# A change to a kernel

A Trainium2 kernel in raw Bass. Each change is traced through the code before it is run; then its result is given, and at the end why.

## The inputs

From the reference program:

~~~python
kernel_name = 'mk_adaln_d1_jaxref_r8_327db2'
_drawn_inputs = setup_inputs
def setup_inputs(seed: int=0):
    np.random.seed(seed)
    _w = jnp.asarray
    def _L0_attn_setup():
        import jax, jax.numpy as jnp
        import numpy as np
        N_HEADS = 16
        PALACE_PERIOD = 8
        def _palace_mask(T, inter_palace_weight):
            idx = jnp.arange(T) % PALACE_PERIOD
            intra = idx[:, None] == idx[None, :]
            w = jax.nn.sigmoid(inter_palace_weight)
            return jnp.where(intra, jnp.float32(1.0), w)
        key = jax.random.key(seed)
        B, T, D = (2, 256, 128)
        x = jax.random.normal(key, (B, T, D), dtype=jnp.float32)
        inter_palace_weight = jnp.array(0.1, dtype=jnp.float32)
        return {'x': x, 'inter_palace_weight': inter_palace_weight}
    _L0_attn_in = _L0_attn_setup()
    def _L0_ffn_setup():
        import jax, jax.numpy as jnp
        import numpy as np
        B, L, D = (2, 256, 128)
        E = 15
        H = D * 1
        K = 3
        T = 1.0
        key = jax.random.key(seed)
        ks = jax.random.split(key, 12)
        s = 0.02
        return {'x': jax.random.normal(ks[0], (B, L, D), dtype=jnp.float32), 'router_W': jax.random.normal(ks[1], (D, E), dtype=jnp.float32) * s, 'router_b': jnp.zeros((E,), dtype=jnp.float32), 'sW1': jax.random.normal(ks[2], (D, H), dtype=jnp.float32) * s, 'sb1': jnp.zeros((H,), dtype=jnp.float32), 'sW2': jax.random.normal(ks[3], (H, D), dtype=jnp.float32) * s, 'sb2': jnp.zeros((D,), dtype=jnp.float32), 'eW1': jax.random.normal(ks[4], (E, D, H), dtype=jnp.float32) * s, 'eb1': jnp.zeros((E, H), dtype=jnp.float32), 'eW2': jax.random.normal(ks[5], (E, H, D), dtype=jnp.float32) * s, 'eb2': jnp.zeros((E, D), dtype=jnp.float32)}
    _L0_ffn_in = _L0_ffn_setup()
    _L0_c = _w((lambda *s: np.random.randn(*s).astype(np.float32) * 0.05)(2, 128))
    _L0_wmod = _w((lambda *s: np.random.randn(*s).astype(np.float32) * 0.05)(128, 6 * 128) * 128 ** (-0.5))
    _d = {'L0_attn_x': _L0_attn_in['x'], 'L0_attn_inter_palace_weight': _L0_attn_in['inter_palace_weight'], 'L0_ffn_router_W': _L0_ffn_in['router_W'], 'L0_ffn_router_b': _L0_ffn_in['router_b'], 'L0_ffn_sW1': _L0_ffn_in['sW1'], 'L0_ffn_sb1': _L0_ffn_in['sb1'], 'L0_ffn_sW2': _L0_ffn_in['sW2'], 'L0_ffn_sb2': _L0_ffn_in['sb2'], 'L0_ffn_eW1': _L0_ffn_in['eW1'], 'L0_ffn_eb1': _L0_ffn_in['eb1'], 'L0_ffn_eW2': _L0_ffn_in['eW2'], 'L0_ffn_eb2': _L0_ffn_in['eb2'], 'L0_c': _L0_c, 'L0_wmod': _L0_wmod}
    _x0 = _d['L0_attn_x']
    _d['L0_attn_x'] = jax.random.normal(jax.random.fold_in(jax.random.key(seed), 1), (2, 1024, 128), dtype=_x0.dtype)
    del _x0
    return _d
def setup_inputs(seed=0):
    import zlib
    import numpy as np
    out = dict(_drawn_inputs(seed))
    spreads = {'L0_ffn_router_b': (0.0, 0.8),
     'L0_ffn_sb1': (0.0, 0.8),
     'L0_ffn_sb2': (0.0, 0.287),
     'L0_ffn_eb1': (0.0, 0.8),
     'L0_ffn_eb2': (0.0, 0.8)}
    factors = {'L0_ffn_router_W': 8.0,
     'L0_ffn_sW1': 7.359,
     'L0_ffn_sW2': 5.814,
     'L0_ffn_eW1': 8.0,
     'L0_ffn_eW2': 8.0}
    for name, (base, spread) in spreads.items():
        noise = np.random.default_rng([zlib.crc32(name.encode()), seed]).standard_normal(out[name].shape)
        drawn = base * np.exp(spread * noise) if base else spread * noise
        out[name] = jnp.asarray(drawn.astype(out[name].dtype))
    for name, factor in factors.items():
        out[name] = (out[name] * factor).astype(out[name].dtype)
    return out
~~~

## The kernel

This version passes the check below. Parts that the changes do not touch are left out, as marked.

~~~python
from contextlib import ExitStack
import concourse.bass as bass
from concourse import mybir
F32 = mybir.dt.float32
F32R = mybir.dt.float32r
BF16 = mybir.dt.bfloat16
I32 = mybir.dt.int32
U32 = mybir.dt.uint32
ALU = mybir.AluOpType
ACT = mybir.ActivationFunctionType
AX = mybir.AxisListType
RMAX = bass.bass_isa.ReduceOp.max
B, T, D = 2, 1024, 128
H, HD = 16, 8
C = 8
M = T // C
E, K = 15, 3
NT = B * T
TILES = B * C
HG = B * H
G = 4
EPS = 1e-5
SCALE = HD ** -0.5
SAFE_EXPONENT = 60.0
ROUNDING = 1.001
PARTS = 3
ROWS = PARTS * PARTS * HD
KROWS = ROWS + PARTS
NG = HG // G
KEY_LOADS, QUERY_LOADS, SHIFT_LOADS = PARTS, 1, 2
STEPS = 2 * C
ITERS = HG // G // 2
SEC = G * C + 1
BODY = 2 * SEC
OUT_AT = 6
H2T_AT, LOGIT_AT, CWT_AT = 12, 20, SEC + 18
SLOTS = 3
CH = 512
HALVES = T // CH
FCH = T // CH
FALL = FCH * (E + 1)
UPB = 3
WARM_UP = 10
RING = 6
def adaln_block(nc, x, ipw, router_w, router_b, sw1, sb1, sw2, sb2, ew1, eb1, ew2, eb2, cvec, wmod, out,
                force_exact=True):
    ctx = ExitStack()
    with ctx:
        def sb(name, shape, dt=F32):
            return ctx.enter_context(nc.sbuf_tensor(name, shape, dt))
        def ps(name, shape):
            return ctx.enter_context(nc.psum_tensor(name, shape, F32))
        def sem(name):
            return ctx.enter_context(nc.semaphore(name))
# ... lines 55 to 58 left out
        part = sb("part", [128, B, PARTS, 2, T], BF16)
# ... lines 60 to 110 left out
        cwT = free[0:E, 3 * T:5 * T].rearrange("e (b t) -> e b t", b=B)
        w1_raw, w1_hi = free[:, 0:(E + 1) * D], free[:, (E + 1) * D:2 * (E + 1) * D]
        w2_raw, w2_hi = free[:, 2 * (E + 1) * D:3 * (E + 1) * D], (hT_hi[1], hT_lo[1])
        hid = prob[0][:].rearrange("p q (a t) -> p (q a) t", t=CH)
        gat = prob[1][:].rearrange("p q (a t) -> p (q a) t", t=CH)
        with ExitStack() as operands:
            def operand(name, shape):
                return operands.enter_context(nc.sbuf_tensor(name, shape, BF16))
# ... lines 119 to 132 left out
        key_d = nc.dram_tensor("key_d", (NG, PARTS, HD, G, T), BF16, kind="Internal").ap()
        qry_d = nc.dram_tensor("qry_d", (NG, PARTS, HD, G, 2, T), BF16, kind="Internal").ap()
        shift_d = nc.dram_tensor("shift_d", (PARTS, HG, T), BF16, kind="Internal").ap()
        w2_d = nc.dram_tensor("w2_d", (E + 1, D, 2, D), F32, kind="Internal").ap()
        w1_d = nc.dram_tensor("w1_d", (E + 1, D, 2, D), F32, kind="Internal").ap()
        cw_d = nc.dram_tensor("cw_d", (B, E, T), F32, kind="Internal").ap()
# ... lines 139 to 175 left out
        val_ok = [sem("val_ok0"), sem("val_ok1")]
        filled = sem("filled")
        exp_done = sem("exp_done")
        pv_done = sem("pv_done")
# ... lines 180 to 188 left out
        cwT_ok = sem("cwT_ok")
        cw_wr = sem("cw_wr")
        raw_ld = sem("raw_ld")
        split_ok = sem("split_ok")
        split_wr = sem("split_wr")
        ld_ws1 = sem("ld_ws1")
        ld_ws2 = sem("ld_ws2")
# ... lines 196 to 215 left out
        def uses(last=False, first=False):
            extra = {H2T_AT: "h2T", LOGIT_AT: "logit", CWT_AT: "cwT"} if last else {}
            told = []
            for j in range(2):
                section = [("score", j, u // G, u % G) for u in range(G * C)]
                section.insert(OUT_AT, ("none" if first and j == 0 else "turn", j, 0, 0))
                told += section
            for at in sorted(extra):
                told.insert(at, (extra[at], 0, 0, 0))
            return told
        FIRST, MIDDLE, LAST = uses(first=True), uses(), uses(last=True)
        def fill_count(it, r, body):
            return BODY * it - (0 if body is FIRST else 1) + sum(u[0] != "none" for u in body[:r + 1])
        def exp_count(it, units):
            return G * STEPS * it + units
        def pv_count(it, step, half):
            return HALVES * STEPS * it - HALVES + HALVES * step + half + 1
        def evac_count(it, j, half):
            return 2 * HALVES * it - HALVES + HALVES * j + half + 1
        def norm_count(it, j):
            return 2 * it + j
        def chunk(b, m, q):
            return FALL * b + FCH * m + q
        def place(b, k):
            return FCH * ((k + b) % 3)
        def exact_wanted(eng):
            eng.wait_ge(flag_ok, 1)
            return eng.value_load(flag[0:1, 0:1], min_val=0, max_val=1)
        OPND_LOADS = KEY_LOADS + QUERY_LOADS + SHIFT_LOADS
        PART_WRITES = 2 * PARTS
        def write_part(eng, b, p, lo, hi, signal):
            n = HALVES * b + HALVES - 1
            if b == 0:
                eng.wait_ge(cut_v, 3 * n + p + 1)
                eng.wait_ge(cut_a, (3, 4, 4)[p])
            else:
                eng.wait_ge(cut_v, 3 * n + (2, 3, 3)[p])
            if p == PARTS - 1:
                eng.wait_ge(cut_p[b], HALVES)
            src = part[32 * lo:32 * hi, b, p]
            lo, hi = NG // B * b + lo, NG // B * b + hi
            eng.dma_start(key_d[lo:hi, p].rearrange("n d q t -> n (d q) t"), src[:, 0]).then_inc(signal, 16)
            eng.dma_start(qry_d[lo:hi, p].rearrange("n d q s t -> n (d q) (s t)"),
                          src.rearrange("f s t -> f (s t)")).then_inc(signal, 16)
        def write_shift(eng):
            eng.dma_start(shift_d.rearrange("p (b h) (c m) -> p b (h c) m", b=B, c=C).rearrange("p b q m -> q p b m"),
                          spart[:].rearrange("q p (b m) -> q p b m", b=B)).then_inc(shift_wr, 16)
        def in_groups(row):
            return row.rearrange("p (n q d) -> p n d q", q=G, d=HD)
        def grouped(row):
            return row.rearrange("p (n d q) -> p n d q", q=G, d=HD)
        def over_classes(row):
            return row.unsqueeze(1).broadcast_to((128, C, D))
        def cols(b):
            return slice(b * D, (b + 1) * D)
        def experts(eng, b, lo, hi, work):
            if hi - lo > 1:
                with eng.Fori(lo, hi) as i:
                    for k in range(3):
                        work(i, k)
            else:
                for k in range(3):
                    work(lo, k)
        @block.sync
        def _(sp):
            with nc.allow_non_contiguous_dma(reason="small transposed vectors"):
                sp.dma_start(cT[:], cvec.rearrange("b d -> d b")).then_inc(ld_c, 16)
                sp.dma_start(x_sb[:, :, cols(0)], x[0].rearrange("(m c) d -> m c d", c=C)).then_inc(ld_x[0], 16)
# ... lines 284 to 292 left out
            def load_key_part(dst, n, a, signal):
                at = HD * PARTS * a
                src = key_d[bass.ds(n, 1), a].rearrange("n d q t -> n d (q t)")
                sp.dma_start(dst[at:at + PARTS * HD].rearrange("k q t -> k (q t)"),
                             src.broadcast_to((PARTS, HD, G * T))).then_inc(signal, 16)
            def load_keys(dst, n, signal):
                for a in range(PARTS):
                    load_key_part(dst, n, a, signal)
            def load_queries(dst, n, signal, lo=0, hi=G):
                src = qry_d[bass.ds(n, 1)].rearrange("n p d q s t -> n (p d) (q s t)")
                sp.dma_start(dst[0:ROWS, lo:hi].rearrange("k q s t -> k (q s t)"),
                             src[:, :, 2 * T * lo:2 * T * hi].broadcast_to((PARTS, PARTS * HD, (hi - lo) * 2 * T))
                             ).then_inc(signal, 16)
            def load_shift(n, j, signal):
                for s in range(2):
                    sp.dma_start(qry[j][ROWS:KROWS, :, s], shift_d[:, bass.ds(G * n, G)]).then_inc(signal, 16)
            def load_group(it, j):
                n = 2 * it + j
                load_shift(n, j, opnd[j])
                load_keys(keys[j], n, opnd[j])
                load_queries(qry[j], n, opnd[j])
            for p in range(PARTS):
                write_part(sp, 0, p, 0, 1, first_wr[p])
            def wait_first_parts(n):
                for p in range(n):
                    sp.wait_ge(first_wr[p], 32)
            exact = exact_wanted(sp)
            with sp.If(exact > 0):
                sp.sem_inc(rest_go, 1)
                wait_first_parts(PARTS)
                for b in range(B):
                    sp.wait_ge(part_wr[b], 16 * PART_WRITES)
                with sp.Fori(0, NG) as n:
                    sp.wait_ge(ex_max, G * C * n + C)
                    load_keys(keys[0], n, ex_ld)
                    load_queries(qry[0], n, ex_ld)
                sp.wait_ge(ex_max, C * HG + C)
                sp.wait_ge(shift_wr, 16)
                sp.wait_ge(spart_ok, 2)
                write_shift(sp)
                sp.wait_ge(shift_wr, 32)
            sp.wait_ge(consts, 5)
            for p in range(PARTS):
                sp.wait_ge(first_wr[p], 32)
                load_key_part(keys[0], 0, p, opnd[0])
            load_queries(qry[0], 0, first_q[0], 0, G // 2)
            sp.wait_ge(shift_wr, 16)
            load_shift(0, 0, opnd[0])
            load_queries(qry[0], 0, first_q[1], G // 2, G)
            sp.sem_inc(rest_go, 1)
            sp.wait_ge(part_wr[0], 16 * PART_WRITES)
            load_group(0, 1)
            def load_first_layer(e, k):
                sp.dma_start(w1[k][:], w1_d[e]).then_inc(w1_ld[k], 16)
                sp.dma_start(b1[k][:], eb1[e].rearrange("(h o) -> h o", o=1)).then_inc(w1_ld[k], 16)
            def load_second_layer(b, e, k):
                if b:
                    sp.dma_start(w2s[k][:], w2_d[e]).then_inc(w2_ld[k], 16)
                else:
                    sp.dma_start(w2[k][:], ew2[e]).then_inc(w2_ld[k], 16)
            for k in range(3):
                load_second_layer(0, k, k)
            sp.wait_ge(part_wr[1], 16 * PART_WRITES)
            sp.dma_start(w1_raw[:, 0:E * D].rearrange("d (e h) -> d e h", e=E), ew1.rearrange("e d h -> d e h")
                         ).then_inc(raw_ld, 16)
            sp.dma_start(w1_raw[:, E * D:], sw1).then_inc(raw_ld, 16)
            sp.dma_start(w2_raw[:, 0:E * D].rearrange("d (e h) -> d e h", e=E), ew2.rearrange("e d h -> d e h")
                         ).then_inc(raw_ld, 16)
            sp.dma_start(w2_raw[:, E * D:], sw2).then_inc(raw_ld, 16)
            sp.wait_ge(split_ok, 2)
            for s, w in enumerate((w1_hi, w1_raw)):
                sp.dma_start(w1_d[:, :, s].rearrange("e d h -> d e h"), w.rearrange("d (e h) -> d e h", h=D)
                             ).then_inc(split_wr, 16)
            sp.wait_ge(split_ok, 2 + HALVES + 1)
            sp.dma_start(w2_d[:, :, 1].rearrange("e d h -> d e h"), w2_raw.rearrange("d (e h) -> d e h", h=D)
                         ).then_inc(split_wr, 16)
            for half, w in enumerate(w2_hi):
                e = (E + 1) // 2 * half
                sp.dma_start(w2_d[e:e + (E + 1) // 2, :, 0].rearrange("e d h -> d e h"),
                             w[:].bitcast(F32).rearrange("d (e h) -> d e h", h=D)).then_inc(split_wr, 16)
            sp.wait_ge(split_wr, 16 * 5)
            sp.dma_start(ws1[:], w1_d[E]).then_inc(ld_ws1, 16)
            for k in range(3):
                load_first_layer(k, k)
            with sp.Fori(1, ITERS) as it:
                for j in range(2):
                    sp.wait_ge(filled, BODY * it + SEC * (j + 1) - 1 - BODY)
                    load_group(it, j)
            def load_row(b, e, k):
                sp.dma_start(cwb[k], cw_d[b, bass.ds(e, 1), :].broadcast_to((128, T))).then_inc(row_ld[k], 16)
            def load_expert(b, i, k, first=False):
                before = chunk(0, E - 2 + k, FCH - 1) if first else chunk(b, 3 * i + k - 2, FCH - 1)
                if not (first and k == 0):
                    sp.wait_ge(hid_ok, UPB + before + 1)
                    load_first_layer(3 * i + k, k)
                sp.wait_ge(gat_ok, RING + before + 1)
                load_row(b, 3 * i + k, k)
                sp.wait_ge(l2_done, RING + before + 1)
                load_second_layer(b, 3 * i + k, k)
            for b in range(B):
                if b:
                    sp.wait_ge(filled, BODY * ITERS + 3)
                    sp.dma_start(ws2s[:], w2_d[E]).then_inc(ld_ws2, 16)
                    sp.wait_ge(hid_ok, UPB + chunk(0, E - 2, FCH - 1) + 1)
                    load_first_layer(0, 0)
                sp.wait_ge(cwT_ok, b + 1)
                sp.dma_start(cw_d[b], cwT[:, b]).then_inc(cw_wr, 16)
                sp.wait_ge(cw_wr, 16 * b + 16)
                for k in range(3):
                    if b:
                        load_expert(b, 0, k, first=True)
                    else:
                        load_row(b, k, k)
                with sp.Fori(1, E // 3) as i:
                    for k in range(3):
                        load_expert(b, i, k)
            out_v = out.rearrange("b (m c) d -> b m c d", c=C)
            for b in range(B):
                for half in range(HALVES):
                    lo, hi = half * C // HALVES, (half + 1) * C // HALVES
                    sp.wait_ge(y_ok, HALVES * b + half + 1)
                    sp.dma_start(out_v[b, :, lo:hi], h_sb[:, lo:hi, cols(b)]).then_inc(out_wr, 16)
            sp.wait_ge(out_wr, 16 * B * HALVES)
        @block.gpsimd
        def _(pool):
            pool.sem_inc(gat_ok, RING)
            nc.gpsimd.memset(ones[:], 1.0).then_inc(consts, 1)
            nc.gpsimd.memset(ident[:], 0.0).then_inc(pool_seq, 1)
            pool.wait_ge(pool_seq, 1)
            nc.gpsimd.affine_select(out=ident[:], in_=ident[:], compare_op=ALU.not_equal, fill=1.0, base=0,
                                    pattern=[[-1, 128]], channel_multiplier=1).then_inc(consts, 1)
            nc.gpsimd.iota(iota[:], [[1, E]], base=0, channel_multiplier=0,
                           allow_small_or_imprecise_dtypes=True).then_inc(consts, 1)
            for j in range(2):
                nc.gpsimd.memset(val[j][:], 0.0).then_inc(pool_seq, 1)
            pool.wait_ge(pool_seq, 3)
            for j in range(2):
                last = nc.gpsimd.memset(val[j][:, :, :, HD:HD + 1], 1.0)
            last.then_inc(consts, 1)
            for j in range(2):
                last = nc.gpsimd.memset(keys[j][:], 1.0)
            last.then_inc(consts, 1)
            def copy_values(it, j):
                at = 2 * G * HD * it + G * HD * j
                nc.gpsimd.tensor_copy(val[j][:, :, :, 0:HD],
                                      h_sb[:, :, bass.ds(at, G * HD)].rearrange("m c (d q) -> m c q d", q=G)
                                      ).then_inc(val_ok[j], 1)
            def modulate(b):
                pool.wait_ge(hT_mm, HALVES * (b + 1))
                h_b = h_sb[:, :, cols(b)]
                if b == 0:
                    third_part(0)
                nc.gpsimd.tensor_tensor(h_b, h_b, over_classes(mod[:, 1, cols(b)]), ALU.mult).then_inc(hmod_ok, 1)
                if b == 0:
                    third_part(1)
                pool.wait_ge(hmod_ok, 2 * b + 1)
                nc.gpsimd.tensor_tensor(h_b, h_b, over_classes(mod[:, 0, cols(b)]), ALU.add).then_inc(hmod_ok, 1)
            def third_part(half):
                at = slice(half * CH, (half + 1) * CH)
                pool.wait_ge(cut_a, 2 * half + 2)
                nc.gpsimd.tensor_tensor(part[:, 0, 2, 1, at], rem[:, 1, at], part[:, 0, 1, 1, at],
                                        ALU.subtract).then_inc(cut_p[0], 1)
            pool.wait_ge(ca1_ok, 1)
            modulate(0)
            pool.wait_ge(consts, 5)
            pool.wait_ge(hmod_ok, 2)
            for j in range(2):
                copy_values(0, j)
            pool.wait_ge(rest_go, 1)
            for p in range(PARTS):
                write_part(pool, 0, p, 1, NG // B, part_wr[0])
            modulate(1)
            for p in range(PARTS):
                write_part(pool, 1, p, 0, NG // B, part_wr[1])
            pool.wait_ge(hmod_ok, 4)
            with pool.Fori(1, ITERS) as it:
                for j in range(2):
                    pool.wait_ge(pv_done, pv_count(it, -C if j == 0 else 0, HALVES - 1))
                    copy_values(it, j)
            for q in range(FCH):
                at = place(0, -1) + q
                pool.wait_ge(hid_ok, UPB + q + 1)
                nc.gpsimd.tensor_tensor(gat[:, at], hid[:, at], ones[:, 0:1].broadcast_to((128, CH)),
                                        ALU.mult).then_inc(gat_ok, 1)
            def weight(i, k):
                pool.wait_ge(row_ld[k], 16 * (i + 1))
                for q in range(FCH):
                    n, at = chunk(0, 3 * i + k + 1, q), place(0, k) + q
                    pool.wait_ge(hid_ok, UPB + n + 1)
                    pool.wait_ge(l2_done, n + 1)
                    nc.gpsimd.tensor_tensor(gat[:, at], hid[:, at], cwb[k][:, q * CH:(q + 1) * CH],
                                            ALU.mult).then_inc(gat_ok, 1)
            experts(pool, 0, 0, E // 3, weight)
            def low_part(m, at):
                pool.wait_ge(ghi_ok, FCH * m + 1)
                nc.gpsimd.tensor_tensor(gat_lo[:, at], gat[:, at], gat_hi[:, at].bitcast(F32),
                                        ALU.subtract).then_inc(glo_ok[0], 1)
            low_part(0, place(1, -1))
            experts(pool, 1, 0, E // 3, lambda i, k: low_part(3 * i + k + 1, place(1, k)))
        @block.scalar
        def _(act):
            act.sem_inc(hid_ok, UPB)
            act.wait_ge(ld_c, 32)
            nc.scalar.activation(sil[:, 0], cT[:], ACT.Exp, scale=-1.0).then_inc(act_exp, 1)
            nc.scalar.activation(wcol[:, 1:2], wcol[:, 0:1], ACT.Exp, scale=-1.0).then_inc(act_exp, 1)
            act.wait_ge(ld_wm, 16)
            nc.scalar.activation(grouped(wmp[:]), in_groups(wm[:, 0:2 * D]), ACT.Copy).then_inc(wmp_ok, 1)
            act.wait_ge(consts, 2)
            act.wait_ge(silu_ok, 1)
            for b in range(B):
                nc.scalar.activation(silb[:, b], ones[:], ACT.Copy, scale=sil[:, 3, b:b + 1]).then_inc(silb_ok, 1)
            act.wait_ge(mod_mm, 1)
            nc.scalar.activation(modT[:].rearrange("p k b -> p (k b)"), slot[2][:, CH:CH + 3 * B],
                                 ACT.Copy).then_inc(mod_ok, 1)
            nc.scalar.activation(mod[:, 0:2], acc[:, 0:CH], ACT.Copy).then_inc(mod_ok, 1)
            act.wait_ge(mod_mm, 2)
            nc.scalar.activation(mod[:, 2:4], acc[:, CH:T], ACT.Copy).then_inc(mod_ok, 1)
            nc.scalar.activation(mod[:, 4], slot[2][:, 0:B * D], ACT.Copy).then_inc(mod_ok, 1)
            act.wait_ge(aff_ok, 1)
            for b in range(B):
                for half in range(HALVES):
                    act.wait_ge(hT_mm, HALVES * b + half + 1)
                    at = slice(half * CH, (half + 1) * CH)
                    nc.scalar.activation(hT[:, b * T + half * CH:b * T + (half + 1) * CH], z_slot[b][:, at],
                                         ACT.Identity, bias=modT[:, 0, b:b + 1], scale=aff[:, 0, b:b + 1]
                                         ).then_inc(hT_ok, 1)
                    if b == 0:
                        nc.scalar.activation(hw[:, at], z_slot[b][:, at], ACT.Identity, bias=aff[:, 2, b:b + 1],
                                             scale=aff[:, 1, b:b + 1]).then_inc(hw_ok, 1)
                        act.wait_ge(hw_ok, half + 1)
                        nc.scalar.activation(part[:, b, 0, 1, at], hw[:, at], ACT.Copy).then_inc(cut_a, 1)
                        act.wait_ge(rem_ok, half + 1)
                        nc.scalar.activation(part[:, b, 1, 1, at], rem[:, 1, at], ACT.Copy).then_inc(cut_a, 1)
                if b == 0:
                    act.wait_ge(reach_ok, 1)
                    nc.scalar.activation(spart[:], spart1[:].unsqueeze(2).broadcast_to((128, PARTS, B * 128)),
                                         ACT.Copy).then_inc(spart_ok, 1)
                    act.wait_ge(spart_ok, 1)
                    write_shift(act)
            def h2_to_sbuf(b, src):
                nc.scalar.activation(hT[:, b * T:(b + 1) * T], src[:], ACT.Copy).then_inc(h2T_ok, 1)
            def exp_logits(b):
                act.wait_ge(lsub, b + 1)
                nc.scalar.activation(lg[:, b, 1], lg[:, b, 0], ACT.Exp).then_inc(lexp, 1)
            def weights_to_sbuf(b, src):
                nc.scalar.activation(cwT[:, b], src[0:E, :], ACT.Copy).then_inc(cwT_ok, 1)
            def exps(it, body):
                for r, (kind, j, c, q) in enumerate(body):
                    if kind in ("none", "turn", "logit"):
                        continue
                    act.wait_ge(filled, fill_count(it, r, body))
                    if kind == "h2T":
                        h2_to_sbuf(0, slot[r % SLOTS])
                    elif kind == "cwT":
                        weights_to_sbuf(0, slot[r % SLOTS])
                    else:
                        step = C * j + c
                        if q == 0 and not (body is FIRST and step < 2):
                            act.wait_ge(pv_done, pv_count(it, step - 1, HALVES - 1))
                        nc.scalar.activation(prob[c % 2][:, q, :], slot[r % SLOTS][:], ACT.Exp,
                                             scale=SCALE).then_inc(exp_done, 1)
                    if body is LAST and r == LOGIT_AT + 4:
                        exp_logits(0)
            exps(0, FIRST)
            with act.Fori(1, ITERS - 1) as it:
                exps(it, MIDDLE)
            exps(ITERS - 1, LAST)
            def hidden(b, m, at, bias):
                for q in range(FCH):
                    n = chunk(b, m, q)
                    act.wait_ge(l1_done, n + 1)
                    act.wait_ge(gat_ok, n + 1)
                    nc.scalar.activation(hid[:, at + q], up_bank[(at + q) % UPB], ACT.Relu,
                                         bias=bias).then_inc(hid_ok, 1)
            def gated(b):
                for q in range(FCH):
                    act.wait_ge(l2_done, RING + chunk(b, E, q) + 1)
                    nc.scalar.activation(hT[:, b * T + q * CH:b * T + (q + 1) * CH], sums[b][:, q * CH:(q + 1) * CH],
                                         ACT.Identity, bias=gbT[:, 3, b:b + 1], scale=gbT[:, 2, b:b + 1]
                                         ).then_inc(ffT_ok, 1)
            def to_f32r(b, i, k):
                act.wait_ge(w1_ld[k], 32 * (E // 3 * b + i + 1))
                nc.scalar.activation(w1r[k][:], w1[k][:], ACT.Copy).then_inc(w1_ok, 1)
            def routed(b, i, k):
                hidden(b, 3 * i + k + 1, place(b, k), b1[k][:])
                if b:
                    second_to_f32r(i, k)
                to_f32r(b, i + (k + 2) // 3, (k + 2) % 3)
            def second_to_f32r(i, k):
                act.wait_ge(w2_ld[k], 16 * (E // 3 + i + 1))
                nc.scalar.activation(w2r[k][:], w2s[k][:], ACT.Copy).then_inc(w2_ok, 1)
            act.wait_ge(ld_ws1, 16)
            nc.scalar.activation(ws1r[:], ws1[:], ACT.Copy).then_inc(ws1_ok, 1)
            to_f32r(0, 0, 0)
            to_f32r(0, 0, 1)
            hidden(0, 0, place(0, -1), bs1[:])
            def routed0(i, k):
                routed(0, i, k)
            experts(act, 0, 0, 2, routed0)
            routed0(2, 0)
            act.wait_ge(h2T_mm, 1)
            h2_to_sbuf(1, slot[2])
            routed0(2, 1)
            routed0(2, 2)
            routed0(3, 0)
            exp_logits(1)
            routed0(3, 1)
            routed0(3, 2)
            routed0(4, 0)
            act.wait_ge(cwT_mm, 1)
            weights_to_sbuf(1, slot[2])
            routed0(4, 1)
            routed0(4, 2)
            act.wait_ge(ld_ws2, 16)
            nc.scalar.activation(ws2r[:], ws2s[:], ACT.Copy).then_inc(w2_ok, 1)
            hidden(1, 0, place(1, -1), bs1[:])
# ... lines 609 to 611 left out
            routed(1, 0, 2)
            experts(act, 1, 1, E // 3 - 1, lambda i, k: routed(1, i, k))
            routed(1, E // 3 - 1, 0)
            for k in range(1, 3):
# ... lines 616 to 619 left out
        def _(dve):
            seq = [0]
            v = nc.vector
            def link(ins):
                seq[0] += 1
                ins.then_inc(dve_seq, 1)
                dve.wait_ge(dve_seq, seq[0])
# ... lines 627 to 630 left out
            def moments(src, b, lo=0, hi=C):
                for c in range(lo, hi):
                    last = v.bn_stats(stats[:, b, c], src[:, c, cols(b)])
                return last
            def statistics(b):
                for c in range(C):
                    last = v.bn_aggr(mv[:, b, c], stats[:, b, c])
                link(last)
                var, y, t = rstd[:, b, 0], rstd[:, b, 1], rstd[:, b, 2]
                link(v.tensor_scalar(var, mv[:, b, :, 1], EPS, None, ALU.add))
                link(v.tensor_scalar(rint[:, b, 0], var.bitcast(I32), 1, None, ALU.logical_shift_right))
                link(v.tensor_scalar(rint[:, b, 1], rint[:, b, 0], -1.0, float(0x5F3759DF), ALU.mult, ALU.add))
                for guess in (rint[:, b, 1].bitcast(F32), y, y):
                    link(v.tensor_tensor(t, guess, guess, ALU.mult))
                    link(v.scalar_tensor_tensor(t, t, -0.5, var, ALU.mult, ALU.mult))
                    link(v.scalar_tensor_tensor(y, t, 1.5, guess, ALU.add, ALU.mult))
            def normalised(src, b, reorder=False, lo=0, hi=C):
                for c in range(lo, hi):
                    z_c, x_c = h_sb[:, c, cols(b)], src[:, c, cols(b)]
                    if reorder:
                        z_c, x_c = grouped(z_c), in_groups(x_c)
                    last = v.tensor_scalar(z_c, x_c, mv[:, b, c, 0:1],
                                           rstd[:, b, 1, c:c + 1], ALU.subtract, ALU.mult)
                return last
            def modulated(b, add_row, mul_row):
                h_b = h_sb[:, :, cols(b)]
                link(v.tensor_tensor(h_b, h_b, over_classes(mod[:, mul_row, cols(b)]), ALU.mult))
                return v.tensor_tensor(h_b, h_b, over_classes(mod[:, add_row, cols(b)]), ALU.add)
            def gate(dst, tmp):
                link(v.tensor_scalar(tmp, dst, -1.0, 0.25, ALU.mult, ALU.max))
                link(v.tensor_tensor(tmp, tmp, dst, ALU.max))
                link(v.tensor_scalar(dst, dst, 0.0, 2.0, ALU.is_ge, ALU.mult))
                link(v.scalar_tensor_tensor(dst, dst, -1.0, tmp, ALU.add, ALU.mult))
# ... lines 664 to 695 left out
            dve.wait_ge(mod_ok, 1)
            link(v.tensor_scalar(aff[:, 0], modT[:, 1], 1.0, None, ALU.add))
            link(v.reciprocal(wcol[:, 2:3], wcol[:, 1:2]))
            v.tensor_scalar(aff[:, 1], aff[:, 0], wcol[:, 2:3], None, ALU.mult)
            v.tensor_scalar(aff[:, 2], modT[:, 0], wcol[:, 2:3], None, ALU.mult).then_inc(aff_ok, 1)
            normalised(x_sb, 0, True, 0, C // 2).then_inc(z_ok, 1)
            normalised(x_sb, 0, True, C // 2, C).then_inc(z_ok, 1)
            dve.wait_ge(mod_ok, 2)
            v.tensor_scalar(mod[:, 1], mod[:, 1], 1.0, None, ALU.add).then_inc(ca1_ok, 1)
            dve.wait_ge(ld_x[1], 16)
            moments(x_sb, 1, 0, C // 2)
            cut(0)
            v.tensor_reduce(reach[:, 1:2], mod[:, 0], AX.X, ALU.max, apply_absolute_value=True)
            link(v.tensor_reduce(reach[:, 0:1], mod[:, 1], AX.X, ALU.max, apply_absolute_value=True))
            link(v.tensor_scalar(reach[:, 2:3], reach[:, 1:2], float(HD) ** 0.5, None, ALU.mult))
            link(v.scalar_tensor_tensor(reach[:, 3:4], reach[:, 0:1], float(D) ** 0.5, reach[:, 2:3], ALU.mult, ALU.add))
            link(v.scalar_tensor_tensor(reach[:, 4:5], reach[:, 3:4], -ROUNDING, reach[:, 3:4], ALU.mult, ALU.mult))
            limit = 1.0 if force_exact else -SAFE_EXPONENT / SCALE
            v.tensor_scalar(flag[:], reach[:, 4:5], limit, None, ALU.is_lt).then_inc(flag_ok, 1)
            link(v.tensor_copy(spart1[:, 0:1], reach[:, 4:5]))
            link(v.tensor_tensor(reach[:, 5:6], reach[:, 4:5], spart1[:, 0:1], ALU.subtract))
            link(v.tensor_copy(spart1[:, 1:2], reach[:, 5:6]))
            v.tensor_tensor(spart1[:, 2:3], reach[:, 5:6], spart1[:, 1:2], ALU.subtract).then_inc(reach_ok, 1)
            statistics(1)
            normalised(x_sb, 1, True, 0, C // 2).then_inc(z_ok, 1)
            normalised(x_sb, 1, True, C // 2, C).then_inc(z_ok, 1)
            cut(1)
            exact = exact_wanted(dve)
            with dve.If(exact > 0):
                dve.sem_inc(ex_max, C)
                with dve.Fori(0, NG) as n:
                    for u in range(G * C):
                        dve.wait_ge(ex_mm, G * C * n + u + 1)
                        v.reduce_max(shift[:].rearrange("p g c -> p (g c)")[:, bass.ds(G * C * n + u, 1)],
                                     slot[u % 2][:], AX.X, negate=True).then_inc(ex_max, 1)
                dve.wait_ge(shiftT_mm, 1)
                dve.wait_ge(shift_wr, 16)
                sT = acc[:, 0:B * 128]
                v.tensor_copy(spart[:, 0], sT).then_inc(ex_seq, 1)
                dve.wait_ge(ex_seq, 1)
                v.tensor_tensor(srem[:], sT, spart[:, 0], ALU.subtract).then_inc(ex_seq, 1)
                dve.wait_ge(ex_seq, 2)
                v.tensor_copy(spart[:, 1], srem[:]).then_inc(ex_seq, 1)
                dve.wait_ge(ex_seq, 3)
                v.tensor_tensor(spart[:, 2], srem[:], spart[:, 1], ALU.subtract).then_inc(spart_ok, 1)
            dve.wait_ge(mod_ok, 4)
            v.tensor_copy(gbT[:, 0], modT[:, 2])
            link(v.tensor_scalar(mod[:, 4], mod[:, 4], 1.0, None, ALU.add))
            gate(mod[:, 2], modt[:])
            gate(gbT[:, 0], gbT[:, 1])
            dve.wait_ge(ld_ffn, 96)
            link(v.tensor_copy(gbT[:, 2], gbT[:, 0]))
            link(v.tensor_scalar(gbT[:, 3], gbT[:, 0], b2c[:, 0:1], None, ALU.mult))
            def split_weights():
                dve.wait_ge(raw_ld, 64)
                v.tensor_copy(w1_hi.bitcast(F32R), w1_raw).then_inc(split_ok, 1)
                dve.wait_ge(split_ok, 1)
                v.tensor_tensor(w1_raw.bitcast(F32R), w1_raw, w1_hi, ALU.subtract).then_inc(split_ok, 1)
                for half, hi in enumerate(w2_hi):
                    v.tensor_copy(hi[:], w2_raw[:, half * T:(half + 1) * T]).then_inc(split_ok, 1)
                dve.wait_ge(split_ok, 2 + HALVES)
                for half, hi in enumerate(w2_hi):
                    raw = w2_raw[:, half * T:(half + 1) * T]
                    last = v.tensor_tensor(raw.bitcast(F32R), raw, hi[:].bitcast(F32), ALU.subtract)
                last.then_inc(split_ok, 1)
            def split_rows(b):
                src = hT[:, b * T:(b + 1) * T]
                dve.wait_ge(h2T_ok, b + 1)
                link(v.tensor_copy(hT_hi[b][:], src))
                v.tensor_tensor(hT_lo[b][:], src, hT_hi[b][:].bitcast(F32), ALU.subtract).then_inc(h2s_ok, 1)
            def take_sums(it, j):
                for half in range(HALVES):
                    dve.wait_ge(pv_done, pv_count(it, C * j, half))
                    v.tensor_copy(oT[:, half * CH:(half + 1) * CH],
                                  acc[:, half * CH:(half + 1) * CH]).then_inc(evac, 1)
            def divide(it, j, count, src):
                dve.wait_ge(filled, count)
                sums = src[:].rearrange("m (c q k) -> m c q k", c=C, q=G)
                link(v.reciprocal(rden[:], sums[:, :, :, HD]))
                at = G * HD * (2 * it + j - 1)
                v.tensor_tensor(attn[:, :, at:at + G * HD].rearrange("m c (q d) -> m c q d", q=G),
                                sums[:, :, :, 0:HD], rden[:].unsqueeze(3).broadcast_to((128, C, G, HD)),
                                ALU.mult).then_inc(norm_done, 1)
            def residual(b):
                a = attn[:, :, cols(b)]
                link(v.tensor_tensor(a, a, over_classes(mod[:, 2, cols(b)]), ALU.mult))
                link(v.tensor_tensor(a, a, x_sb[:, :, cols(b)], ALU.add))
            def route(b, src):
                def over_tiles(row):
                    return row.unsqueeze(1).broadcast_to((128, C, E))
                def over_experts(col):
                    return col.unsqueeze(2).broadcast_to((128, C, E))
                l0, l1, l2, l3 = (lg[:, b, k] for k in range(4))
                link(v.tensor_tensor(l0, src[:, 0:16 * C].rearrange("p (t e) -> p t e", e=16)[:, :, 0:E],
                                     over_tiles(rb[:]), ALU.add))
                link(v.reduce_max(lred[:, b, 0], l0, AX.X))
                v.tensor_tensor(l0, l0, over_experts(lred[:, b, 0]), ALU.subtract).then_inc(lsub, 1)
                dve.wait_ge(lexp, b + 1)
                link(v.tensor_reduce(lred[:, b, 1], l1, AX.X, ALU.add))
                link(v.reciprocal(lred[:, b, 2], lred[:, b, 1]))
                link(v.tensor_tensor(l0, l1, over_experts(lred[:, b, 2]), ALU.mult))
                for c in range(C):
                    last = v.max(top[:, b, c], l0[:, c])
                link(last)
                for c in range(C):
                    last = v.max_index(topi[:, b, c], top[:, b, c], l0[:, c])
                link(last)
                link(v.tensor_copy(topf[:, b], topi[:, b]))
                link(v.tensor_tensor(l1, over_tiles(iota[:]), over_experts(topf[:, b, :, 0]), ALU.is_equal))
                for k in range(1, K):
                    link(v.tensor_tensor(l2, over_tiles(iota[:]), over_experts(topf[:, b, :, k]), ALU.is_equal))
                    link(v.tensor_tensor(l1, l1, l2, ALU.add))
                v.tensor_tensor(l3, l0, l1, ALU.mult).then_inc(cw_ok, 1)
            for it in range(ITERS):
                body = FIRST if it == 0 else LAST if it == ITERS - 1 else MIDDLE
                for j in range(2):
                    if it + j == 0:
                        continue
                    take_sums(it, j)
                    r = body.index(("turn", j, 0, 0))
                    divide(it, j, fill_count(it, r, body), slot[r % SLOTS])
                    if (it, j) == (0, 1):
                        split_weights()
                    if (it, j) == (ITERS // 2, 0):
                        dve.wait_ge(norm_done, norm_count(it, j))
                        residual(0)
                        link(moments(attn, 0))
                        statistics(0)
                        link(normalised(attn, 0))
                        modulated(0, 3, 4).then_inc(h_ok, 1)
                    if (it, j) == (ITERS - 1, 0):
                        r = body.index(("logit", 0, 0, 0))
                        dve.wait_ge(filled, fill_count(it, r, body))
                        route(0, slot[r % SLOTS])
                        split_rows(0)
            take_sums(ITERS, 0)
            divide(ITERS, 0, fill_count(ITERS - 1, len(LAST), LAST) + 1, slot[2])
            dve.wait_ge(norm_done, norm_count(ITERS, 0))
            residual(1)
            link(moments(attn, 1))
# ... lines 836 to 841 left out
            def weight(m, at, row):
                for q in range(FCH):
# ... lines 844 to 846 left out
                    if row is None:
                        if q == 0:
                            dve.wait_ge(gat_ok, RING + FALL)
                            dve.wait_ge(filled, BODY * ITERS + 3)
                        ins = v.tensor_copy(g, hid[:, at + q])
                    else:
# ... lines 853 to 859 left out
            def routed(i, k):
                dve.wait_ge(row_ld[k], 16 * (E // 3 + i + 1))
                weight(3 * i + k + 1, place(1, k), cwb[k])
            def output(b):
                for half in range(HALVES):
                    lo, hi = half * C // HALVES, (half + 1) * C // HALVES
                    dve.wait_ge(y_mm, HALVES * b + half + 1)
                    v.tensor_tensor(h_sb[:, lo:hi, cols(b)], attn[:, lo:hi, cols(b)],
                                    y_sums[b][:].rearrange("m (c d) -> m c d", c=C)[:, lo:hi], ALU.add).then_inc(y_ok, 1)
# ... lines 869 to 874 left out
        def _(pe):
            mm = nc.tensor.matmul
            def turn(dst, src, lo=0, hi=C):
                for c in range(lo, hi):
                    last = nc.tensor.transpose(dst[:, c * M:(c + 1) * M], src(c), ident[:])
                return last
            pe.sem_inc(l2_done, RING)
            pe.wait_ge(wmp_ok, 1)
            pe.wait_ge(silu_ok, 1)
            for k, w_k in enumerate((wmp[:, 0:D], wmp[:, D:2 * D], wm[:, 5 * D:6 * D])):
                mm(slot[2][:, CH + k * B:CH + (k + 1) * B], w_k, sil[:, 3], start=True, stop=True)
            def spread_modulation(dst, w, n):
                for b in range(B):
                    last = mm(dst.rearrange("p (k b d) -> p k b d", k=n, b=B)[:, :, b], silb[:, b], w,
                              start=True, stop=True)
                return last
# ... lines 891 to 894 left out
            def keep_busy(times):
                for _ in range(times):
                    mm(slot[1][:, 0:128], ones[:], ones[:], start=True, stop=True)
# ... lines 898 to 906 left out
            def scores(dst, j, q, c, rows):
                k_c = keys[j][0:rows, q, c * M:(c + 1) * M]
                for half in range(HALVES):
                    lo, hi = half * CH, (half + 1) * CH
                    cuts = [(lo, hi, 1)]
                    if lo <= c * M < hi:
                        cuts = [(lo, c * M, 1), (c * M, (c + 1) * M, 0), ((c + 1) * M, hi, 1)]
                    for a, z, s in cuts:
                        if z > a:
                            last = mm(dst[:, a:z], k_c, qry[j][0:rows, q, s, a:z], start=True, stop=True)
                return last
            exact = exact_wanted(pe)
            with pe.If(exact > 0):
                pe.wait_ge(hT_ok, HALVES * B)
                with pe.Fori(0, NG) as n:
                    pe.wait_ge(ex_ld, 16 * (KEY_LOADS + QUERY_LOADS) * (n + 1))
                    for u in range(G * C):
# ... lines 924 to 932 left out
            def weigh(jv, cp, half):
                for q in range(G):
                    last = mm(acc[32 * q:32 * q + 32, half * CH:(half + 1) * CH], val[jv][:, cp, q, :],
                              prob[cp % 2][:, q, half * CH:(half + 1) * CH], start=cp == 0, stop=cp == C - 1,
                              tile_position=(0, 32 * q))
                last.then_inc(pv_done, 1)
            def logits(b, dst):
                for c in range(C):
                    last = mm(dst[:, 16 * c:16 * c + E], hT[:, b * T + c * M:b * T + (c + 1) * M], rw[:],
                              start=True, stop=True)
                return last
            def turn_weights(b, dst):
                return turn(dst[0:E], lambda c: lg[:, b, 3, c])
# ... lines 946 to 966 left out
            def attend(it, body):
                for r, (kind, j, c, q) in enumerate(body):
                    if kind == "none":
                        continue
                    dst = slot[r % SLOTS]
                    free_slot(it, r, body)
                    if kind == "turn":
                        pe.wait_ge(evac, evac_count(it, j, HALVES - 1))
                        turn(dst, lambda c: oT[:, c * M:(c + 1) * M]).then_inc(filled, 1)
                    elif kind == "h2T":
                        pe.wait_ge(h_ok, 1)
                        turn(dst, lambda c: h_sb[:, c, cols(0)]).then_inc(filled, 1)
                    elif kind == "logit":
                        pe.wait_ge(h2T_ok, 1)
                        pe.wait_ge(ld_ffn, 96)
                        logits(0, dst).then_inc(filled, 1)
                    elif kind == "cwT":
                        pe.wait_ge(cw_ok, 1)
                        turn_weights(0, dst).then_inc(filled, 1)
                    if kind != "score":
                        continue
                    if c == 0 and q == 0:
                        pe.wait_ge(opnd[j], 16 * (OPND_LOADS * (it + 1) - (QUERY_LOADS if j == 0 else 0)))
                    if body is FIRST and j == 0 and c == 0 and q % 2 == 0:
                        pe.wait_ge(first_q[q // 2], 16)
                    scores(dst, j, q, c, KROWS).then_inc(filled, 1)
                    step = C * j + c
                    if q % 2 == 1 and not (body is FIRST and step == 0):
# ... lines 995 to 1005 left out
            attend(0, FIRST)
            with pe.Fori(1, ITERS - 1) as it:
                attend(it, MIDDLE)
            attend(ITERS - 1, LAST)
            pe.wait_ge(exp_done, exp_count(ITERS, 0))
            for half in range(HALVES):
                weigh(1, C - 1, half)
            def up(b, m, at, w):
                for q in range(FCH):
                    pe.wait_ge(hid_ok, chunk(b, m, q) + 1)
                    dst, at_q = up_bank[(at + q) % UPB], slice(q * CH, (q + 1) * CH)
                    mm(dst, w[:, 0], hT_hi[b][:, at_q], start=True, stop=False)
                    mm(dst, w[:, 0], hT_lo[b][:, at_q], start=False, stop=False)
                    mm(dst, w[:, 1], hT_hi[b][:, at_q], start=False, stop=True).then_inc(l1_done, 1)
            def down(b, m, at, w, start=False, stop=False):
                for q in range(FCH):
                    dst = sums[b][:, q * CH:(q + 1) * CH]
                    if b:
                        pe.wait_ge(ghi_ok, FCH * m + q + 1)
                        mm(dst, w[:, 0], gat_hi[:, at + q], start=start, stop=False)
                        mm(dst, w[:, 1], gat_hi[:, at + q], start=False, stop=False)
                        pe.wait_ge(glo_ok[q], m + 1)
                        mm(dst, w[:, 0], gat_lo[:, at + q], start=False, stop=stop).then_inc(l2_done, 1)
                    else:
                        pe.wait_ge(gat_ok, RING + chunk(b, m, q) + 1)
                        mm(dst, w[:], gat[:, at + q], start=start, stop=stop).then_inc(l2_done, 1)
            def loaded(b, i, k):
                pe.wait_ge(w1_ok, E * b + 3 * i + k + 1)
            def routed(b, i, k, last=False):
                if not last:
                    k1, i1 = (k + 1) % 3, i + (k + 1) // 3
                    loaded(b, i1, k1)
                    up(b, 3 * i + k + 2, place(b, k1), w1r[k1])
                else:
                    second_biases(b)
                if b:
                    pe.wait_ge(w2_ok, 3 * i + k + 2)
                else:
                    pe.wait_ge(w2_ld[k], 16 * (i + 1))
                down(b, 3 * i + k + 1, place(b, k), (w2r if b else w2)[k], stop=last)
            def second_biases(b):
                for q in range(FCH):
                    mm(sums[b][:, q * CH:(q + 1) * CH], b2r[:], cwT[:, b, q * CH:(q + 1) * CH], start=False, stop=False)
# ... lines 1049 to 1051 left out
            up(0, 0, place(0, -1), ws1r)
            pe.wait_ge(evac, evac_count(ITERS, 0, HALVES - 1))
            turn(slot[2], lambda c: oT[:, c * M:(c + 1) * M]).then_inc(filled, 1)
            loaded(0, 0, 0)
            up(0, 1, place(0, 0), w1r[0])
# ... lines 1057 to 1075 left out
            def back(b):
                for half in range(HALVES):
                    pe.wait_ge(ffT_ok, FCH * b + half + 1)
                    turn(y_sums[b], lambda c: hT[:, b * T + c * M:b * T + (c + 1) * M], half * C // HALVES,
                         (half + 1) * C // HALVES).then_inc(y_mm, 1)
# ... lines 1081 to 1086 left out
_INS = ["L0_attn_x", "L0_attn_inter_palace_weight", "L0_ffn_router_W", "L0_ffn_router_b", "L0_ffn_sW1",
        "L0_ffn_sb1", "L0_ffn_sW2", "L0_ffn_sb2", "L0_ffn_eW1", "L0_ffn_eb1", "L0_ffn_eW2", "L0_ffn_eb2",
        "L0_c", "L0_wmod"]
def kernel(**inputs):
    import numpy as np
    import concourse.bacc as bacc
    from concourse.bass_utils import run_bass_kernel_spmd
    nc = bacc.Bacc("TRN2", target_bir_lowering=False, num_devices=1)
    arrays, args = {}, []
    for name in _INS:
# ... lines 1097 to 1100 left out
        args.append(nc.dram_tensor(f"in_{name}", a.shape, mybir.dt.from_np(a.dtype), kind="ExternalInput").ap())
    out = nc.dram_tensor("out", (B, T, D), F32, kind="ExternalOutput").ap()
# ... lines 1103 to 1106 left out
~~~

## The check

Each version is built for the chip and then run in the instruction-level simulator with its race detector on. The run must end, and the outputs must be finite and agree with the reference within bounds. A version can fail by a data race, a semaphore race, a deadlock, NaN or inf, wrong values, a read of memory that it has not written, or a refusal by the build. The simulator fills memory that was never written with NaN and refuses most reads of bytes that still belong to an earlier tile.

## Change 1, to the kernel above

~~~diff
--- before.py
+++ after.py
@@ -359,25 +359,14 @@
             sp.dma_start(w2_raw[:, 0:E * D].rearrange("d (e h) -> d e h", e=E), ew2.rearrange("e d h -> d e h")
                          ).then_inc(raw_ld, 16)
             sp.dma_start(w2_raw[:, E * D:], sw2).then_inc(raw_ld, 16)
-            sp.wait_ge(split_ok, 2)
-            for s, w in enumerate((w1_hi, w1_raw)):
-                sp.dma_start(w1_d[:, :, s].rearrange("e d h -> d e h"), w.rearrange("d (e h) -> d e h", h=D)
-                             ).then_inc(split_wr, 16)
-            sp.wait_ge(split_ok, 2 + HALVES + 1)
-            sp.dma_start(w2_d[:, :, 1].rearrange("e d h -> d e h"), w2_raw.rearrange("d (e h) -> d e h", h=D)
-                         ).then_inc(split_wr, 16)
-            for half, w in enumerate(w2_hi):
-                e = (E + 1) // 2 * half
-                sp.dma_start(w2_d[e:e + (E + 1) // 2, :, 0].rearrange("e d h -> d e h"),
-                             w[:].bitcast(F32).rearrange("d (e h) -> d e h", h=D)).then_inc(split_wr, 16)
+            with sp.Fori(1, ITERS) as it:
+                for j in range(2):
+                    sp.wait_ge(filled, BODY * it + SEC * (j + 1) - 1 - BODY)
+                    load_group(it, j)
             sp.wait_ge(split_wr, 16 * 5)
             sp.dma_start(ws1[:], w1_d[E]).then_inc(ld_ws1, 16)
             for k in range(3):
                 load_first_layer(k, k)
-            with sp.Fori(1, ITERS) as it:
-                for j in range(2):
-                    sp.wait_ge(filled, BODY * it + SEC * (j + 1) - 1 - BODY)
-                    load_group(it, j)
             def load_row(b, e, k):
                 sp.dma_start(cwb[k], cw_d[b, bass.ds(e, 1), :].broadcast_to((128, T))).then_inc(row_ld[k], 16)
             def load_expert(b, i, k, first=False):
@@ -465,6 +454,17 @@
             for p in range(PARTS):
                 write_part(pool, 1, p, 0, NG // B, part_wr[1])
             pool.wait_ge(hmod_ok, 4)
+            pool.wait_ge(split_ok, 2)
+            for s, w in enumerate((w1_hi, w1_raw)):
+                pool.dma_start(w1_d[:, :, s].rearrange("e d h -> d e h"), w.rearrange("d (e h) -> d e h", h=D)
+                             ).then_inc(split_wr, 16)
+            pool.wait_ge(split_ok, 2 + HALVES + 1)
+            pool.dma_start(w2_d[:, :, 1].rearrange("e d h -> d e h"), w2_raw.rearrange("d (e h) -> d e h", h=D)
+                         ).then_inc(split_wr, 16)
+            for half, w in enumerate(w2_hi):
+                e = (E + 1) // 2 * half
+                pool.dma_start(w2_d[e:e + (E + 1) // 2, :, 0].rearrange("e d h -> d e h"),
+                             w[:].bitcast(F32).rearrange("d (e h) -> d e h", h=D)).then_inc(split_wr, 16)
             with pool.Fori(1, ITERS) as it:
                 for j in range(2):
                     pool.wait_ge(pv_done, pv_count(it, -C if j == 0 else 0, HALVES - 1))
~~~

### Trace

1. The hunks, in order.
   - Hunk 1 (`block.sync`): removes `wait_ge(split_ok, 2)`, two DMAs into `w1_d`, `wait_ge(split_ok, 2 + HALVES + 1)`, one DMA into `w2_d[:, :, 1]` and two into `w2_d[..., 0]`. It moves the `Fori(1, ITERS)` group loads above `sp.wait_ge(split_wr, 16 * 5)`.
   - Hunk 2 (`block.gpsimd`): adds the same waits and five DMAs after `pool.wait_ge(hmod_ok, 4)`, before the `copy_values` loop. Sources are `w1_hi`, `w1_raw`, `w2_raw` and `w2_hi`.

2. Could the Pool waits form a cycle? `split_ok` comes from `split_weights`, called at `(it, j) == (0, 1)` after `take_sums(0, 1)`, which needs `pv_count(0, 8, 1)` = -2 + 16 + 1 + 1 = 16. That is steps 0 to 7, fed by `val[0]`, which `copy_values(0, 0)` filled before the new waits. The turn stands behind j = 1 scores, which use `opnd[1]`, loaded by `load_group(0, 1)` before the raw loads. `raw_ld` reaches 64 from four SP DMAs issued before the moved loop. `split_ok` then counts 1, 2, 4, 5, and the second Pool wait asks for 2 + 2 + 1 = 5. Nothing there needs Pool work queued behind the waits.

3. Does the SP loop finish? ITERS = 32 / 4 / 2 = 4, so trips are 1, 2, 3. BODY = 66 and SEC = 33. Waits are 66 + 33 - 1 - 66 = 32 and 65 at trip 1, 98 and 131 at trip 2, 164 and 197 at trip 3. FIRST gives 65 fills and each MIDDLE 66, so 197 = 65 + 132 is complete after `it` = 2, before group 3 is needed. `copy_values(1, 0)` waits for `pv_count(1, -8, 1)` = 32 - 2 - 16 + 2 = 16, reached at about the point of the split. `split_wr` gets 5 x 16 = 80 from Pool. No deadlock follows.

4. Are the Pool DMAs legal? Sources are SBUF F32 views, destinations DRAM F32; `w2_hi` is bitcast to F32, so nothing is cast. Each run is 128 x 4 = 512 bytes. The first two transfers have 128 x 16 = 2048 runs each. No rule in the code is broken.

5. Are `w1_d` and `w2_d` written before they are read? `ws1`, `load_first_layer` and every later `w2_d` read follow `sp.wait_ge(split_wr, 16 * 5)` on SP. The full 80 means all five landed; those reads are closed.

6. Which later writes hit the DMA sources? With (E + 1) * D = 2048 = 2T, `w1_raw` is `free[:, 0:2048]`, `w1_hi` is 2048 to 4096 and `w2_raw` is 4096 to 6144. `cwT = free[0:E, 3 * T:5 * T]` is columns 3072 to 5120 on partitions 0 to 14. It overlaps `w1_hi` at 3072 to 4096 and `w2_raw` at 4096 to 5120. The `cwT` write for b = 0 is `nc.scalar.activation(cwT[:, b], ...)`, columns 3072 to 4096, in `exps(ITERS - 1, LAST)`.

7. What orders that ACT write after the Pool DMA has read `w1_hi`? Before the change the chain was `split_wr` >= 80 on SP, then `load_group(1, 0)` and later groups, `opnd`, PE scores, `filled`, ACT. After the change SP reaches the `split_wr` wait only after the last `load_group`. What follows it is `ld_ws1` and `w1_ld`; ACT waits on `ld_ws1` only after `exps(ITERS - 1, LAST)` has ended. So that path is gone for the b = 0 write.

8. Could Pool carry the order? After issuing the five DMAs Pool runs `copy_values`, whose `val_ok` feeds PE. That follows the issue only; Pool never waits on `split_wr`. The Trainium skill's page "DMA: Bandwidth & Descriptors" says the completion semaphore is the ordering an author has, and that data has landed only once its full increment has arrived. Issue on the Pool queue therefore closes nothing. The DVE path (`split_ok`, `route`, `cw_ok`) is ordered before the DMA issue or beside it, never after completion. The ACT waits at the write are on `filled`, which traces back to `cw_ok`, `h_ok`, `evac` and `opnd`, none behind `split_wr`. The suspicion stands: a DMA read of `w1_hi` and an ACT write of the same bytes have nothing between them.

9. Remaining reuses. `cwT[:, 1]`, columns 4096 to 5120 over `w2_raw`, is written after ACT's `ld_ws1` wait, so it is ordered. `hT_hi[1]` and `hT_lo[1]` are rewritten by `split_rows(1)`, which waits for `h2T_ok` of 2; ACT signals that after `ld_ws1`, also closed. Other users of `free` lie in lines left out; attend, free_slot and weight are partly left out too, and no verdict is taken from them.

10. Weighing. Counts, termination, operands and the DRAM reads hold. The unordered pair is a matter of missing semaphore edges, so it exists on every schedule even though the DMA would usually finish long before the last iteration; values would likely come out right, but a race detector that follows order should report the `w1_hi` read against the `cwT[:, 0]` write. The forecast is a data race.

Verdict before the run: it fails with a data race (chance of passing: 10 in 100).

### Result

The version failed with a data race.

~~~text
RaceCondition: Single-core race (core 0)
WRITE(part) without proper synchronization with prior op READ(part) that updates split_wr to 16, but this WRITE only waited on split_wr >= 0. The prior op is SDMA packets on SWDGE queue 0 (qPoolDynamic) engines 0,1,2,3,4,5,6,7,8,9,10,11,12,13,14,15 (#12 on engine 0).
Prior Instruction I-547 :  PL DMACopy wait:S[split_ok]>=2 out=[dt.float32@w1_d_set:[[256, 128], [32768, 16], [1, 128]]] in=[dt.float32@part_set+2048:[[6144, 128], [128, 16], [1, 128]]] queue=qPoolDynamic mode=Copy oob_is_err=True cce_op=AluOpType.bypass single_packet=False ant_dge_precooked=False  update:S[split_wr]+=16
Current Instruction I-1294 : ACT Activation wait:S[filled]>=249 out=[dt.float32@part_set+3072:[[6144, 15], [1, 1024]]] in=[dt.float32@slot0_set:[[1024, 15], [1, 1024]], 0, 1, 0] func=ActivationFunctionType.Copy  update:S[cwT_ok]++1
~~~

## Trying a fix

Steps 6 to 8 found this fault: I-547 is Pool's w1_hi DMA, I-1294 ACT's cwT[:, 0] copy from column 3072, waiting only on filled >= 249. The repair must put all five split_wr completions, 80, before that write; ACT is the writer, so the wait belongs there.

~~~diff
--- before.py
+++ after.py
@@ -545,4 +545,5 @@
                         h2_to_sbuf(0, slot[r % SLOTS])
                     elif kind == "cwT":
+                        act.wait_ge(split_wr, 16 * 5)
                         weights_to_sbuf(0, slot[r % SLOTS])
                     else:
~~~

At split_wr of 80 every Pool DMA has finished reading its source, so the cwT[:, 0] write is ordered behind I-547. Only five increments of 16 exist, and none of them needs ACT's cwT copy, so no cycle or counting race is expected. The remaining risk is another alias in left-out lines, such as the places of hT_hi[0] and hT_lo[0], which DVE writes without that order. Chance of passing: 86 in 100.

The patched version passed the check.

The run confirms that an ACT wait at the `cwT` entry closes the reported pair; the patched version was not run on a chip. It cures the fault. It gives up the freedom to write `cwT[:, 0]` before all five copies end, and keeps the Pool copies and the early group loads. The wait could also stand inside `weights_to_sbuf`. The forecast's worry about `hT_hi[0]` and `hT_lo[0]` rested on left-out lines; the check reported nothing there.

## Why change 1 failed

A compute engine's write over a DMA's source bytes needs an order behind that DMA's completion. The rule comes from the message and from the Trainium skill's DMA page: the full completion increment gives that order, a partial count does not. Before the change, `sp.wait_ge(split_wr, 16 * 5)` stood ahead of the `load_group` loop and protected these lines.

On a chip, a late copy could store routing weights in `w1_d`. The distance in time makes that unlikely, but nothing forbids it (not run).

The trace in hindsight. The forecast before the first run was right. Steps 6 and 7 decided it: the column overlap, and the lost path from `split_wr` through `opnd` and `filled`. Step 8 rested partly on left-out lines, since the wait on `val_ok` and the body of `free_slot` are not printed; the message's "only waited on split_wr >= 0" settles that doubt. Step 9's claim that `split_rows(1)` is ordered through `ld_ws1` and `h2T_ok` holds for the printed definitions; its call is not printed. The patched version adds no wait there and passed.

To carry over. When a wait on a DMA's completion moves behind other loads on its queue, list every later writer of that DMA's source bytes and every later reader or writer of its destination, overlapping views included, and check that each still reaches the completion count through some chain of waits. One order that needs no wait is that a later packet's write in one ring comes after an earlier packet's read there; it does not reach across rings or to a compute engine.
